# A change to a kernel

A Trainium2 kernel in raw Bass. Each change is traced through the code before it is run; then its result is given, and at the end why.

## The inputs

From the reference program:

~~~python
kernel_name = 'mk_macaron_d4_jaxref_r8_9ecdd6'
~~~

The reference program's inputs, by name, type and shape:

~~~text
L0_attn_x: float32 [4, 512, 128]
L0_attn_wq: float32 [128, 128]
L0_attn_bq: float32 [128]
L0_attn_wu: float32 [128, 128]
L0_attn_bu: float32 [128]
L0_ffn_router_w: float32 [128, 8]
L0_ffn_w0_kernel: float32 [8, 128, 688]
L0_ffn_w1_kernel: float32 [8, 128, 688]
L0_ffn_wo_kernel: float32 [8, 688, 128]
L1_attn_attention_mask: int32 [4, 512]
L1_attn_Wk: float32 [128, 128]
L1_attn_bk: float32 [128]
L1_attn_Wka: float32 [128, 128]
L1_attn_bka: float32 [128]
L1_attn_Wv: float32 [128, 128]
L1_attn_bv: float32 [128]
L1_attn_gamma: float32 [128]
L1_attn_beta: float32 [128]
L1_ffn_w1_w: float32 [512, 128]
L1_ffn_w1_s: float32 [512]
L1_ffn_w2_w: float32 [512, 128]
L1_ffn_w2_s: float32 [512]
L1_ffn_h1_w: float32 [512, 512]
L1_ffn_h1_s: float32 [512]
L1_ffn_h2_w: float32 [512, 512]
L1_ffn_h2_s: float32 [512]
L1_ffn_w3_w: float32 [128, 512]
L1_ffn_w3_s: float32 [128]
L2_attn_Wq: float32 [128, 128]
L2_attn_bq: float32 [128]
L2_attn_Wk: float32 [128, 128]
L2_attn_bk: float32 [128]
L2_attn_Wv: float32 [128, 128]
L2_attn_bv: float32 [128]
L2_attn_Wo: float32 [128, 128]
L2_attn_bo: float32 [128]
L2_ffn_Wr: float32 [128, 8]
L2_ffn_br: float32 [8]
L2_ffn_W_up: float32 [4, 128, 341]
L2_ffn_b_up: float32 [4, 341]
L2_ffn_W_down: float32 [8, 341, 128]
L2_ffn_b_down: float32 [8, 128]
L3_attn_w_q: float32 [128, 128]
L3_attn_w_k: float32 [128, 128]
L3_attn_w_v: float32 [128, 128]
L3_attn_w_o: float32 [128, 128]
L3_ffn_Wr: float32 [128, 8]
L3_ffn_br: float32 [8]
L3_ffn_W1: float32 [8, 128, 512]
L3_ffn_b1: float32 [8, 512]
L3_ffn_W2: float32 [8, 512, 256]
L3_ffn_b2: float32 [8, 256]
L3_ffn_W3: float32 [8, 256, 128]
L3_ffn_b3: float32 [8, 128]
~~~

## The kernel

This version passes the check below. Parts that the changes do not touch are left out, as marked.

~~~python
from contextlib import ExitStack
import numpy as np
import concourse.bass as bass
from concourse import mybir
ALU = mybir.AluOpType
ACT = mybir.ActivationFunctionType
F32 = mybir.dt.float32
BF16 = mybir.dt.bfloat16
F32R = mybir.dt.float32r
I32 = mybir.dt.int32
U32 = mybir.dt.uint32
X = mybir.AxisListType.X
EPS = 1e-5
NT = 16
CHUNKS = 4
FH = 688
L0T = [(i * 128, min(128, FH - i * 128)) for i in range(6)]
FM = 341
L2T = [(0, 128), (128, 128), (256, 85)]
LAST = 12
class Signal:
    def __init__(self, sem):
        self.sem, self.n, self.value, self.counted = sem, 0, {}, False
    def tick(self, *key):
        self.n += 1
        self.value[key] = self.n
        return self.sem, 1
    def land(self, *key):
        self.n += 16
        self.value[key] = self.n
        return self.sem, 16
    def at(self, *key):
        return self.sem, self.value[key] if self.counted else 1
    def now(self):
        return self.sem, self.n
class Queue:
    def __init__(self, e, counting=False):
        self.e, self.passed, self.counting = e, {}, counting
    def wait_ge(self, sem, value):
        if value and self.passed.get(sem.name, 0) < value:
            self.passed[sem.name] = value
            self.e.wait_ge(sem, value)
class Counting:
    def __getattr__(self, name):
        return lambda *a, **k: self
class Stage:
    def __init__(self, pe, act, dve, pool, sp, banks=None, free=None):
# ... lines 48 to 58 stand in the diff
def mm3(e, o, l, r, start=True, stop=True):
    e.matmul(o, l[0], r[0], start=start, stop=False)
    e.matmul(o, l[0], r[1], start=False, stop=False)
    return e.matmul(o, l[1], r[0], start=False, stop=stop)
def build(nc, ins, out):
    ctx = ExitStack()
    with ctx:
        signals = []
        def signal(name):
            signals.append(Signal(ctx.enter_context(nc.semaphore(name))))
            return signals[-1]
        sb = lambda n, s, d=F32: ctx.enter_context(nc.sbuf_tensor(n, s, d))
        wide = [ctx.enter_context(nc.psum_tensor(f"bank{i}", [128, 1024], F32))[:, :] for i in range(4)]
        bank = [wide[i // 2][:, i % 2 * 512:i % 2 * 512 + 512] for i in range(8)]
# ... lines 73 to 76 left out
        XN, XNr = zip(*[pair(f"xn{i}", [128, NT, 128]) for i in range(2)])
        XT, XTr = zip(*[pair(f"xT{i}", [128, 2048]) for i in range(2)])
# ... lines 79 to 84 left out
        mem = {"n": 0, "used": [], "tensors": {}}
        def take(name, n, dt=F32):
            size = -(-n * (2 if dt == BF16 else 4) // 64) * 64
# ... lines 88 to 95 left out
        def twin(name, n):
            a = take(name, n)
            mem["n"] += 1
            return a, nc.alloc_sbuf_tensor_at(f"{name}l{mem['n']}", [128, n], F32R, offset=mem["used"][-1][0])[:, :]
        def fine(name, n):
            return take(name + "h", n, F32R), take(name + "l", n, F32R)
        def part(pair, *at):
            return [z[at] for z in pair]
        def cF(name):
            a, b = CF_AT[name]
            return cf[:, a:b]
# ... lines 107 to 110 left out
        identb, tri, onesb = cB("ident"), cB("tri"), cB("ones")
        te3 = lambda z: z.rearrange("p (t e) -> p t e", e=8)
# ... lines 113 to 117 left out
        pre_in = [signal("pre_in0"), signal("pre_in1")]
        step, steppool = signal("dve_step"), signal("pool_step")
# ... lines 120 to 122 left out
        feat, xt_set, route_mm, logits = (signal(n) for n in ("feat", "xt_set", "route_mm", "logits"))
        exp_set = signal("exp_set")
        w_hi, w_set, w_lo, x_hi, x_set, x_lo = (signal(n) for n in ("w_hi", "w_set", "w_lo", "x_hi", "x_set", "x_lo"))
        mask_set, rank, slot_set, one_hot, dispatched = (signal(n) for n in ("mask_set", "rank", "slot_set", "one_hot", "dispatched"))
        up_done, gelu_set, down_done, y_done = (signal(n) for n in ("up_done", "gelu_set", "down_done", "y_done"))
        def transpose(e, o, i):
            p = i.shape[0]
            return e.transpose(o, i, ident[0:p, 0:p] if i.dtype == F32 else identb[0:p, 0:p])
# ... lines 131 to 175 left out
        def finish_pe(q, m, c, stage, pre):
            if m < LAST:
                if c == 3:
                    pre.pe(q)
                if m != 4 and c >= 2:
                    features_pe(q, m, c - 2, stage)
        def finish_act(q, m, c, stage, pre):
            if m < LAST:
                if c == 3:
                    pre.act(q)
                if m != 4 and c >= 2:
                    features_act(q, m, c - 2, stage)
                    pre.halve_act(q, c - 2)
        def finish_dve(q, m, c, pre, ready=None):
            if m < LAST:
                if c == 3:
                    pre.dve(q)
                if c > 0:
                    norm_dve(q, m, c - 1)
                q.wait_ge(*(ready or xsum.at(m, c)))
                stats_dve(q, m, c, x, var)
# ... lines 197 to 285 left out
            def halve_act(q, c):
                q.wait_ge(*xn_set.at(m, c))
                q.e.copy(part(hi, c), part(xn, c)).then_inc(*x_hi.tick(m, c))
            def halve_pool(q, c):
                q.wait_ge(*x_hi.at(m, c))
                q.e.tensor_tensor(part(lo, c), part(xn, c), part(hi, c).bitcast(F32), ALU.subtract).then_inc(*x_lo.tick(m, c))
            return Pre(sp, (hi, lo), route=rw, halve_act=halve_act, halve_pool=halve_pool)
        def l0_ffn(n, pre, prepare):
# ... lines 294 to 476 left out
                def up(i, f):
                    fn = L0T[f][1]
                    if 6 * i + f >= 4:
                        q.wait_ge(*hid_set.at(n, *divmod(6 * i + f - 4, 6)))
                    q.wait_ge(*up_done.at(n, i, f))
                    e.activation(qr[(6 * i + f) % 4][0:fn, :], up_bank(i, f)[0][0:fn, :], ACT.Gelu_apprx_tanh, bias=0.0,
                                 scale=1.0).then_inc(*gelu_set.tick(n, i, f))
                def down(i):
                    if i >= 4:
                        q.wait_ge(*turned.at(n, "eo", i // 2 - 2, 1))
                    q.wait_ge(*down_done.at(n, i))
                    e.copy(eoT[i // 2 % 2].rearrange("p (g s c) -> p g s c", g=8, s=2)[:, :, i % 2, :],
                           bank[6].rearrange("p (g c) -> p g c", g=8)).then_inc(*eo_set.tick(n, i))
# ... lines 490 to 527 left out
                def chain(a):
                    a.then_inc(*step.tick())
                    q.wait_ge(*step.now())
# ... lines 531 to 571 left out
                def low(i, f):
                    fn, r = L0T[f][1], ring(i, f)
                    q.wait_ge(*hid_hi.at(n, i, f))
                    e.tensor_tensor(hid[1][r][0:fn, :], qr[(6 * i + f) % 4][0:fn, :], hid[0][r][0:fn, :].bitcast(F32),
                                    ALU.subtract).then_inc(*hid_set.tick(n, i, f))
# ... lines 577 to 630 left out
            def pool(q):
                e = q.e
                def split_in(i, k):
                    w, low = w_in[i % 3][k]
                    q.wait_ge(*w_hi.at(n, i, k))
                    e.tensor_tensor(low, w, wh[i % 2][k].bitcast(F32), ALU.subtract).then_inc(*w_lo.tick(n, i, k))
                def split_out(i):
                    w, low = w_out[i % 2]
# ... lines 639 to 642 left out
                def high(i, f):
                    fn = L0T[f][1]
# ... lines 645 to 666 left out
            def sp(q):
                e = q.e
                def load_in(i):
# ... lines 670 to 673 left out
                    w0, w1 = (ins[f"L0_ffn_w{k}_kernel"][i] for k in range(2))
# ... lines 675 to 677 left out
                def load_out(i):
                    if i >= 2:
                        q.wait_ge(*down_done.at(n, i - 2))
# ... lines 681 to 691 left out
                q.wait_ge(*down_done.at(n, 7))
# ... lines 693 to 695 left out
                nxt.late(q)
            def free(q, what):
                if what == "logits":
                    q.wait_ge(*gates_set.at(n, 3, 1))
                else:
                    q.wait_ge(*(mul_set.at(n, 7, 5) if what < 2 else xt_set.at(m, what - 2)))
            stage = Stage(pe, act, dve, pool, sp, {0: 4, 1: 5, 2: 4, 3: 5, "logits": 6}, free)
            return stage, nxt
# ... lines 704 to 714 stand in the diff
                for s in ("w1", "w2"):
                    e.dma_start(raw[s], ins[s + "T"]).then_inc(*pre_in[m % 2].land(m))
                for s in ("h1", "h2"):
                    e.dma_start(v4(raw[s]), ins[s + "T"].rearrange("(k p) n -> p k n", p=128)).then_inc(*pre_in[m % 2].land(m))
                for i, s in enumerate(("w1_s", "w2_s", "h1_s", "h2_s")):
                    e.dma_start(sc[:, i, :], ins[s]).then_inc(*pre_in[m % 2].land(m))
                e.dma_start(v4(w3), ins["w3T"].rearrange("(k p) n -> p k n", p=128)).then_inc(*pre_in[m % 2].land(m))
                e.dma_start(s3, ins["L1_ffn_w3_s"].partition_broadcast(128)).then_inc(*pre_in[m % 2].land(m))
            def act(q):
                q.wait_ge(*pre_in[m % 2].at(m))
                for s in raw:
                    q.e.copy(W[s][0], raw[s]).then_inc(*w_hi.tick(m, s))
            def dve(q):
                q.wait_ge(*pre_in[m % 2].at(m))
# ... lines 729 to 748 stand in the diff
            uses = []
            for s, c in steps:
                uses += [(k, c, f) for f in range(4) for k in (("a", "b") if s == "up" else (s,))]
            place, before = turns(uses, 6)
            quick = [(s, c, f) for s, c in steps if s in ("up", "h1") for f in range(4)]
            q_at, q_before = turns(quick, 3)
            refills = [(s, c) for s, c in steps if s in ("up", "h1")]
            h_at, h_before = turns(refills, 3)
            wcol = lambda s, o: part(W[s], slice(None), slice(o, o + 128))
            hcol = lambda i, k: part(hr[i], slice(None), slice(k * 512, (k + 1) * 512))
            gone = {"a": gelu_set, "b": l1_q, "h1": gelu_set, "h2": gelu_set, "down": step}
            def pe(q):
                e = q.e
                def claim(use):
                    if before[use]:
                        q.wait_ge(*gone[before[use][0]].at(n, *before[use]))
                    return bank[place[use]]
                def up(c):
                    q.wait_ge(*w_set.at(n, "w2"))
                    q.wait_ge(*x_set.at(n, c))
                    for f in range(4):
                        p = claim(("a", c, f))
                        mm3(e, p, wcol("w1", f * 128), xx[c % 2]).then_inc(*up_done.tick(n, c, f))
                        p = claim(("b", c, f))
                        mm3(e, p, wcol("w2", f * 128), xx[c % 2]).then_inc(*l1_b.tick(n, c, f))
# ... lines 774 to 782 left out
                def down(c):
# ... lines 784 to 797 left out
            def act(q):
# ... lines 799 to 803 left out
                def claim(s, c, f):
                    b = q_before[s, c, f]
                    if b:
                        q.wait_ge(*(l1_h if b[0] == "up" else l1_g).at(n, *b[1:]))
                    return tr[q_at[s, c, f]]
# ... lines 809 to 823 left out
                def h1(c):
# ... lines 825 to 831 left out
                def h2(c):
# ... lines 833 to 848 left out
            def dve(q):
# ... lines 850 to 856 left out
                def up(c):
                    for f in range(4):
# ... lines 859 to 861 left out
                        e.scalar_tensor_tensor(t, bank[place["b", c, f]], sc[:, 1, f:f + 1], t, ALU.mult, ALU.mult).then_inc(*l1_q.tick(n, "b", c, f))
# ... lines 863 to 867 left out
                def h1(c):
# ... lines 869 to 871 left out
                def down(c):
                    for j in range(4):
# ... lines 874 to 876 left out
                        e.scalar_tensor_tensor(y, bank[place["down", c, j]][:, 0:128], 0.5, s3, ALU.mult, ALU.mult).then_inc(*step.tick(n, "down", c, j))
                        q.wait_ge(*step.now())
                        e.tensor_tensor(x[:, t, :], x[:, t, :], y, ALU.add).then_inc(*xsum.tick(*tile_key(m, t)))
                    finish_dve(q, m, c, nxt)
                q.wait_ge(*pre_in[n % 2].at(n))
                halve_x(0)
                for s, c in steps:
                    if s == "up":
                        up(c)
                    elif s == "h1":
                        h1(c)
# ... lines 888 to 897 stand in the diff
                nxt.late(q)
            def free(q, what):
                if what == "logits":
                    q.wait_ge(*xsum.at(m, 3))
                elif what >= 2:
                    q.wait_ge(*xt_set.at(m, what - 2))
# ... lines 904 to 907 left out
        def pre_l1_attn(m):
            wk, wka, wv, cols = take("wk", 128), take("wka", 128), take("wv", 128), take("cols", 5)
            vals, kw, kk = (take(s, 2048) for s in ("vals", "kw", "kk"))
            keys = [take("keys", 512) for _ in range(2)]
            xn, xT = XN[m % 2], XT[m % 2]
# ... lines 913 to 923 left out
            def claim(q, use):
                b = before[use]
                if b:
                    q.wait_ge(*{"x": w4_xt, "k": key_set, "v": key_set, "w": key_set, "o": xsum}[b[0]].at(
                        *((m + 1, b[1]) if b[0] == "o" else b)))
                return bank[place[use]]
# ... lines 930 to 970 left out
            def act(q):
                project_act(q, 0)
            def dve(q):
                q.wait_ge(*pre_in[m % 2].at(m))
                q.e.tensor_scalar(cols[:, 3:4], cols[:, 3:4], 128 ** -0.5, None, ALU.mult).then_inc(*step.tick("bias"))
                turn_dve(q, 0)
# ... lines 977 to 980 left out
        def l1_attn(n, pre, prepare):
            m = n + 1
            xn = XN[n % 2]
            cols, vals, kw, kk, place, claim, turn_pe, turn_dve, project_pe, project_act, project_pool = pre.buf
            cum, pr = take("cum", 2048), take("pr", 2048)
            nxt = prepare(m)
            ones = cF("onesrow")
# ... lines 988 to 1002 left out
            def act(q):
                for c in range(CHUNKS):
                    if c + 1 < CHUNKS:
                        project_act(q, c + 1)
                    if c > 0:
                        finish_act(q, m, c - 1, stage, nxt)
                finish_act(q, m, CHUNKS - 1, stage, nxt)
# ... lines 1010 to 1038 left out
            def pool(q):
                for c in range(CHUNKS):
                    if c + 1 < CHUNKS:
                        project_pool(q, c + 1)
                    if c > 0:
                        finish_pool(q, m, c - 1, nxt)
                finish_pool(q, m, CHUNKS - 1, nxt)
            def sp(q):
                nxt.sp(q)
                for c in range(CHUNKS):
                    finish_sp(q, m, c)
                nxt.late(q)
            def free(q, what):
                if what != "logits" and what >= 2:
# ... lines 1053 to 1239 stand in the diff
                    a.then_inc(*step.tick())
                    q.wait_ge(*step.now())
                q.wait_ge(*logits.at(n))
                q.wait_ge(*pre_in[n % 2].at(n))
                lg = te3(lg_sb[:, :])
                chain(e.tensor_tensor(tmp, lg, wrb.unsqueeze(1).to_broadcast([128, NT, 8]), ALU.add))
                router_dve(q, n, tmp, raw, tmp, mx)
                chain(e.memset(sel[0][:, 3, :], 0.0))
                r4 = raw.unsqueeze(1).to_broadcast([128, 3, NT, 8])
                for s, bit in enumerate(bits):
                    now, lo = sel[s % 2], sel[s % 2][:, 3, :]
                    for j in range(3):
                        a = e.tensor_scalar(cand[:, j, :].bitcast(I32), lo.bitcast(I32), (j + 1) << bit, None, ALU.bitwise_or)
                    chain(a)
                    e.tensor_tensor(cmpb.rearrange("p (j t e) -> p j t e", j=3, e=8), r4, cand.unsqueeze(2).to_broadcast([128, 3, NT, 8]),
                                    ALU.is_ge).then_inc(*found.tick(n, s))
                    q.wait_ge(*counted.at(n, s))
                    chain(e.tensor_reduce(cnt.rearrange("p (j e) -> p j e", e=8),
                                          bank[3][:, 0:384].rearrange("p (j t e) -> p j e t", j=3, e=8), X, ALU.add))
# ... lines 1259 to 1328 stand in the diff
                nxt.late(q)
            def free(q, what):
                if what == "logits":
                    q.wait_ge(*gelu_set.at(n, 15, 2))
                else:
                    q.wait_ge(*(gelu_set.at(n, 15, 2) if what < 2 else xt_set.at(m, what - 2)))
            stage = Stage(pe, act, dve, pool, sp, {0: 0, 1: 1, 2: 0, 3: 1, "logits": 2}, free)
            return stage, nxt
        pr_mm, pr_q, pr_k, pr_v, pr_eq, pr_ek, pr_bias = (signal("lin_" + n) for n in ("mm", "q", "k", "v", "eq", "ek", "bias"))
# ... lines 1338 to 1351 left out
        def l2_attn(n, pre, prepare):
            m = n + 1
            xT = XT[n % 2]
# ... lines 1355 to 1369 left out
            def pe(q):
                e = q.e
                def claim(use):
                    b = before[use]
                    if b:
                        q.wait_ge(*gone[b[0]].at(*((m, b[1]) if b[0] == "out" else (b[1],))))
                    return bank[place[use]]
# ... lines 1377 to 1469 left out
            def pool(q):
# ... lines 1471 to 1477 left out
                    q.wait_ge(*pre_in[n % 2].at(n))
                    e.tensor_tensor(xc, xc, bc4(bob), ALU.add).then_inc(*pr_bias.tick(c))
                project(0)
# ... lines 1481 to 1486 stand in the diff
            def sp(q):
                nxt.sp(q)
                for c in range(CHUNKS):
                    finish_sp(q, m, c)
                nxt.late(q)
            def free(q, what):
                if what == "logits":
                    q.wait_ge(*xsum.at(m, 3))
                elif what >= 2:
                    q.wait_ge(*xt_set.at(m, what - 2))
# ... lines 1497 to 1506 left out
        def pre_l3(m):
            wr, wrb = take("wr", 8), take("wrb", 8)
            def sp(q):
                q.e.dma_start(wr, ins["L3_ffn_Wr"]).then_inc(*pre_in[m % 2].land(m))
                q.e.dma_start(wrb, ins["L3_ffn_br"].partition_broadcast(128)).then_inc(*pre_in[m % 2].land(m))
            return Pre(sp, wrb, route=wr)
        def l3_ffn(n, pre, prepare):
            m = n + 1
            NTL, EARLY = 15, 2
            xn, wrb = XN[n % 2], pre.buf
# ... lines 1517 to 1520 left out
            tmp, mask, mh, wi, cmp8 = (te3(take(s, 128)) for s in ("tmp", "mask", "mh", "wi", "cmp"))
            mx, vm, te, slf, here = (take(s, 16) for s in ("mx", "vm", "te", "slf", "here"))
            mb = take("mb", 128, BF16)
            tot, ahead = take("tot", 128), take("ahead", 128)
# ... lines 1525 to 1535 left out
            et = lambda z: z.rearrange("p (e t) -> p e t", e=8)
# ... lines 1537 to 1547 left out
            def claim(q, use):
                b = before[use]
                if b:
                    q.wait_ge(*gone[b[0]].at(n, *b[1:]))
                return place[use]
            def pe(q):
# ... lines 1554 to 1578 left out
                def down(i):
# ... lines 1580 to 1588 left out
                def last(i):
# ... lines 1590 to 1647 left out
                def chain(a):
                    a.then_inc(*step.tick())
                    q.wait_ge(*step.now())
# ... lines 1651 to 1661 left out
                chain(e.tensor_tensor_scan(cum, cF("onesrow")[:, 0:8], n8, 0.0, ALU.mult, ALU.add))
# ... lines 1663 to 1704 left out
                    e.tensor_tensor(yr[i % 2], place["last", i, 0][:, 0:256].rearrange("p (h n) -> p h n", h=2),
                                    wb[i % 4][4].unsqueeze(1).to_broadcast([128, 2, 128]), ALU.add).then_inc(*l3_y.tick(n, i, 0))
# ... lines 1707 to 1814 left out
            def act(q):
                q.wait_ge(*qk_mm.at(m, 0))
                q.e.activation(full, bank[7], ACT.Identity, bias=bcol, scale=1.0).then_inc(*qk_full.tick(m, 0))
                q.wait_ge(*qk_rem.at(m, 0))
                q.e.copy(parts[1], rem).then_inc(*qk_second.tick(m, 0))
                q.wait_ge(*qk_rest.at(m, 0))
                q.e.copy(parts[2], rem).then_inc(*qk_third.tick(m, 0))
# ... lines 1822 to 2337 left out
        nxt = first_pre = prepare(0)
# ... lines 2339 to 2442 left out
    for part in range(3):
# ... lines 2444 to 2448 left out
        at, o = {}, 0
# ... lines 2450 to 2456 left out
    for part in range(3):
# ... lines 2458 to 2472 left out
def kernel(**inputs):
# ... lines 2474 to 2482 left out
    for f, (f0, fn) in enumerate(L2T):
# ... lines 2484 to 2489 left out
    ins = {n: nc.dram_tensor(f"in_{n}", a.shape, mybir.dt.from_np(a.dtype), kind="ExternalInput").ap()
           for n, a in arrays.items()}
    ins["scratch"] = nc.dram_tensor("scratch", (2, 16, 24, 2048), BF16, kind="Internal").ap()
    ins["sorted_x"] = nc.dram_tensor("sorted_x", (3840, 128), F32, kind="Internal").ap()
    ins["sorted_y"] = nc.dram_tensor("sorted_y", (3840, 128), F32, kind="Internal").ap()
# ... lines 2495 to 2498 left out
~~~

## The check

Each version is built for the chip and then run in the instruction-level simulator with its race detector on. The run must end, and the outputs must be finite and agree with the reference within bounds. A version can fail by a data race, a semaphore race, a deadlock, NaN or inf, wrong values, a read of memory that it has not written, or a refusal by the build. The simulator fills memory that was never written with NaN and refuses most reads of bytes that still belong to an earlier tile.

## Change 1, to the kernel above

~~~diff
--- before.py
+++ after.py
@@ -48,11 +48,11 @@
         self.pe, self.act, self.dve, self.pool, self.sp = pe, act, dve, pool, sp
         self.banks, self.free = banks, free
 class Pre:
-    def __init__(self, sp, buf, pe=None, act=None, dve=None, pool=None, late=None, route=None, halve_act=None, halve_pool=None):
+    def __init__(self, sp, buf, pe=None, act=None, dve=None, pool=None, late=None, route=None, early=None, halve_act=None, halve_pool=None):
         nothing = lambda q: None
         none = lambda q, c: None
         self.sp, self.buf, self.route = sp, buf, route
-        self.halve_act, self.halve_pool = halve_act or none, halve_pool or none
+        self.early, self.halve_act, self.halve_pool = (f or none for f in (early, halve_act, halve_pool))
         self.pe, self.act, self.dve, self.pool, self.late = (f or nothing for f in (pe, act, dve, pool, late))
 def turns(uses, n):
     return ({u: i % n for i, u in enumerate(uses)}, {u: uses[i - n] if i >= n else None for i, u in enumerate(uses)})
@@ -704,11 +704,11 @@
         l1_b, l1_q, l1_h_hi, l1_h = (signal(n) for n in ("l1_b", "l1_q", "l1_h_hi", "l1_h"))
         l1_mid, l1_g_hi, l1_g = (signal(n) for n in ("l1_mid", "l1_g_hi", "l1_g"))
         def pre_l1(m):
-            n0 = len(mem["used"])
-            raw = {"w1": take("w1raw", 512), "w2": take("w2raw", 512), "h1": take("h1raw", 2048), "h2": take("h2raw", 2048)}
-            passing = mem["used"][n0:]
             w3, sc, s3 = take("w3_", 512), take("sc", 16).rearrange("p (a f) -> p a f", a=4), take("s3_", 128)
-            W = {s: fine(s + "_", 512 if s[0] == "w" else 2048) for s in raw}
+            size = {"w1": 512, "w2": 512, "h1": 2048, "h2": 2048}
+            both = {s: twin(s + "_", size[s]) for s in size}
+            raw = {s: both[s][0] for s in size}
+            W = {s: (take(s + "h", size[s], F32R), both[s][1]) for s in size}
             v4 = lambda z: z.rearrange("p (k n) -> p k n", k=4)
             def sp(q):
                 e = q.e
@@ -729,20 +729,17 @@
                 for s in raw:
                     q.wait_ge(*w_hi.at(m, s))
                     q.e.tensor_tensor(W[s][1], raw[s], W[s][0].bitcast(F32), ALU.subtract).then_inc(*w_set.tick(m, s))
-            return Pre(sp, (v4(w3), sc, s3, W, passing), act=act, dve=dve)
+            return Pre(sp, (v4(w3), sc, s3, W), act=act, dve=dve)
         def l1_ffn(n, pre, prepare):
             m = n + 1
             xT = XT[n % 2]
-            w3, sc, s3, W, passing = pre.buf
+            w3, sc, s3, W = pre.buf
             xx = [fine("xx", 512) for _ in range(2)]
             hr = [fine("h", 2048) for _ in range(3)]
             tr = [take("q", 512) for _ in range(3)]
             last = [take("g", 2048).rearrange("p (k n) -> p k n", k=4) for _ in range(2)]
             tmp = take("tmp", 512)
-            kept = mem["used"]
-            mem["used"] = [u for u in kept if u not in passing]
             nxt = prepare(m)
-            mem["used"] = kept
             steps = [("up", 0), ("h1", 0)]
             for c in range(CHUNKS):
                 steps += [("up", c + 1)] * (c + 1 < CHUNKS) + [("h2", c)] + [("h1", c + 1)] * (c + 1 < CHUNKS) + [("down", c)]
@@ -888,10 +885,11 @@
                     elif s == "down":
                         down(c)
             def pool(q):
+                for k in range(4):
+                    nxt.early(q, k)
                 for c in range(CHUNKS):
                     finish_pool(q, m, c, nxt)
             def sp(q):
-                q.wait_ge(*w_set.at(n, "h2"))
                 nxt.sp(q)
                 for c in range(CHUNKS):
                     finish_sp(q, m, c)
@@ -1053,187 +1051,150 @@
                     q.wait_ge(*xt_set.at(m, what - 2))
             stage = Stage(pe, act, dve, pool, sp, {0: 6, 1: 7, 2: 6, 3: 7, "logits": 5}, free)
             return stage, nxt
-        wd_load = signal("wd_load")
-        l2_x = signal("l2_x")
-        l2_m_hi, l2_m_first, l2_m_top, l2_m_end = (signal(n) for n in ("l2_m_hi", "l2_m_first", "l2_m_top", "l2_m_end"))
-        found, counted, gate_set, gate_turn, gate_row = (signal(n) for n in ("found", "counted", "gate_set", "gate_turn", "gate_row"))
-        biased, l2_add = signal("biased"), signal("l2_add")
+        l2_m_hi, l2_m_lo, l2_y = (signal(n) for n in ("l2_m_hi", "l2_m_lo", "l2_y"))
+        found, counted, gate_set = (signal(n) for n in ("found", "counted", "gate_set"))
+        l2_add = signal("l2_add")
         def pre_l2(m):
-            wr, wrb, wu = take("wr", 8), take("wrb", 8), take("wu", 4 * FM)
+            wr, wrb = take("wr", 8), take("wrb", 8)
             bu = take("bu", 12).rearrange("p (g f) -> p g f", g=4)
-            whu = fine("wu", 4 * FM)
+            wu, wul = twin("wu", 4 * FM)
+            wd, wdl = twin("wd", 3 * 8 * 128)
+            wuh, wdh = take("wuh", 4 * FM, F32R), take("wdh", 3 * 8 * 128, F32R)
+            wdv = wd.rearrange("p (f e n) -> p f e n", f=3, e=8)
+            hi, lo = XNr[1 - m % 2], XTr[1 - m % 2]
+            cut = lambda z, c: z[:, c * 512:(c + 1) * 512]
             def sp(q):
                 e = q.e
+                e.dma_start(wu.rearrange("p (g f) -> p g f", g=4), ins["L2_ffn_W_up"].rearrange("g p f -> p g f")).then_inc(*pre_in[m % 2].land(m))
+                for i in range(8):
+                    e.dma_start(wdv[:, 0:2, i, :], ins["L2_ffn_W_down"][i, 0:256].rearrange("(f p) n -> p f n", p=128)).then_inc(*pre_in[m % 2].land(m))
+                e.dma_start(wdv[0:85, 2, :, :], ins["L2_ffn_W_down"][:, 256:FM].rearrange("e p n -> p e n")).then_inc(*pre_in[m % 2].land(m))
+                e.dma_start(wdv[85:86, 2, :, :], ins["L2_ffn_b_down"].rearrange("(a e) n -> a e n", a=1)).then_inc(*pre_in[m % 2].land(m))
                 e.dma_start(wr, ins["L2_ffn_Wr"]).then_inc(*pre_in[m % 2].land(m))
                 e.dma_start(wrb, ins["L2_ffn_br"].partition_broadcast(128)).then_inc(*pre_in[m % 2].land(m))
-                e.dma_start(wu.rearrange("p (g f) -> p g f", g=4), ins["L2_ffn_W_up"].rearrange("g p f -> p g f")).then_inc(*pre_in[m % 2].land(m))
                 e.dma_start(bu[:, :, :], ins["bup"]).then_inc(*pre_in[m % 2].land(m))
-            def act(q):
+            def early(q, k):
+                e = q.e
                 q.wait_ge(*pre_in[m % 2].at(m))
-                q.e.copy(whu[0], wu).then_inc(*w_hi.tick(m))
-            def dve(q):
-                q.wait_ge(*w_hi.at(m))
-                q.e.tensor_tensor(whu[1], wu, whu[0].bitcast(F32), ALU.subtract).then_inc(*w_set.tick(m))
-            return Pre(sp, (wrb, bu, whu), act=act, dve=dve, route=wr)
+                if k == 0:
+                    e.tensor_copy(wuh, wu).then_inc(*w_lo.tick(m, "up high"))
+                    q.wait_ge(*w_lo.now())
+                    e.tensor_tensor(wul, wu, wuh.bitcast(F32), ALU.subtract).then_inc(*w_lo.tick(m, "up"))
+                else:
+                    r, o = slice(0, 128 if k < 3 else 86), slice((k - 1) * 1024, k * 1024)
+                    e.tensor_copy(wdh[r, o], wd[r, o]).then_inc(*w_lo.tick(m, "down high", k))
+                    q.wait_ge(*w_lo.now())
+                    e.tensor_tensor(wdl[r, o], wd[r, o], wdh[r, o].bitcast(F32), ALU.subtract).then_inc(*w_lo.tick(m, "down", k))
+            def halve_act(q, c):
+                q.wait_ge(*xt_set.at(m, c))
+                q.e.copy(cut(hi, c), cut(XT[m % 2], c)).then_inc(*x_hi.tick(m, c))
+            def halve_pool(q, c):
+                q.wait_ge(*x_hi.at(m, c))
+                q.e.tensor_tensor(cut(lo, c), cut(XT[m % 2], c), cut(hi, c).bitcast(F32), ALU.subtract).then_inc(*x_lo.tick(m, c))
+            return Pre(sp, (wrb, bu, (wuh, wul), (wdh, wdl), (hi, lo)), route=wr, early=early, halve_act=halve_act, halve_pool=halve_pool)
         def l2_ffn(n, pre, prepare):
             m = n + 1
-            xn, xT = XN[n % 2], XT[n % 2]
-            wrb, bu, whu = pre.buf
-            wd = take("wd", 3 * 8 * 128)
-            passing = mem["used"][-1:]
-            wdv = wd.rearrange("p (f e n) -> p f e n", f=3, e=8)
-            bd = take("bd", 128)
-            raw, tmp, eq, gt, gate = (te3(take(s, 128)) for s in ("raw", "tmp", "eq", "gt", "gate"))
+            SAVED = 11
+            wrb, bu, whu, whd, xs = pre.buf
+            raw, tmp, gate = (te3(take(s, 128)) for s in ("raw", "tmp", "gate"))
             mx, cnt, need = take("mx", 16), take("cnt", 24), take("need", 8)
             cmpb = take("cmp", 384, BF16)
-            whd = fine("wd", 3 * 8 * 128)
-            xx = [fine("xx", 512) for _ in range(2)]
-            mid = [take("mid", 3 * 512) for _ in range(10)]
-            hl = [fine("mid", 3 * 512) for _ in range(2)]
+            mid = [take("mid", 3 * 512) for _ in range(2)]
+            hl = [fine("mid", 3 * 512) for _ in range(3)]
+            ysb = [take("ysb", 1024) for _ in range(SAVED)]
             sel = [take("sel", 32).rearrange("p (j e) -> p j e", e=8) for _ in range(2)]
             cand = take("cand", 24).rearrange("p (j e) -> p j e", e=8)
             tot, ahead = take("tot", 128), take("ahead", 128)
-            gT = xn[:, :, :].rearrange("p t n -> p (t n)")
-            kept = mem["used"]
-            mem["used"] = [u for u in kept if u not in passing]
             nxt = prepare(m)
-            mem["used"] = kept
             cmp_t = lambda o: cmpb[:, o:o + 128].rearrange("p (t e) -> p t e", e=8)
             b8 = lambda z: z.unsqueeze(1).to_broadcast([128, NT, 8])
             bits = list(range(28, -1, -2))
+            rows = lambda f: 128 if f < 2 else 85
             ups = [(i, f) for i in range(16) for f in range(3)]
             up_at = {u: k for k, u in enumerate(ups)}
-            ups_in = [ups[2 * s:2 * s + 2] for s in range(15)]
-            ups_at = [ups[30 + 3 * i:33 + 3 * i] for i in range(6)]
-            outs = []
+            order, counts, since = [("up", *u) for u in ups[0:6]], 0, 9.0
             for i in range(16):
                 for j in range(4):
-                    outs += ([("b", i, j)] if i % 4 == 1 else []) + [("y", i, j)]
-            y_at, y_before = turns(outs, 5)
-            y_bank = lambda u: bank[(6, 7, 3, 4, 5)[y_at[u]]]
-            def up_pe(q, i, f):
-                e, c, g = q.e, i // 4, i % 4
-                f0, fn = L2T[f]
-                k = up_at[i, f]
-                q.wait_ge(*l2_x.at(n, c))
-                q.wait_ge(*w_set.at(n))
-                if k >= 3:
-                    q.wait_ge(*gelu_set.at(n, *ups[k - 3]))
-                mm3(e, bank[k % 3][0:fn, :], part(whu, slice(None), slice(g * FM + f0, g * FM + f0 + fn)), xx[c % 2]).then_inc(*up_done.tick(n, i, f))
-            def up_act(q, i, f):
-                c, g = i // 4, i % 4
-                if g == 0 and f == 0 and c + 1 < CHUNKS:
-                    halve_x_act(q, c + 1)
-                fn = L2T[f][1]
-                if i >= 10:
-                    q.wait_ge(*(l2_m_first if i < 12 else l2_m_top).at(n, i - 10))
-                    q.wait_ge(*l2_m_end.at(n, i - 10))
-                q.wait_ge(*up_done.at(n, i, f))
-                q.wait_ge(*pre_in[n % 2].at(n))
-                q.e.activation(mid[i % 10][0:fn, f * 512:(f + 1) * 512], bank[up_at[i, f] % 3][0:fn, :], ACT.Silu,
-                               bias=bu[0:fn, g, f:f + 1]).then_inc(*gelu_set.tick(n, i, f))
-            def halve_x_act(q, c):
-                if c >= 2:
-                    q.wait_ge(*up_done.at(n, 4 * c - 5, 2))
-                q.e.copy(xx[c % 2][0], xT[:, c * 512:(c + 1) * 512]).then_inc(*x_hi.tick(n, c))
-            def halve_x_pool(q, c):
-                q.wait_ge(*x_hi.at(n, c))
-                q.e.tensor_tensor(xx[c % 2][1], xT[:, c * 512:(c + 1) * 512], xx[c % 2][0].bitcast(F32), ALU.subtract).then_inc(*l2_x.tick(n, c))
-            def halve_mid_act(q, i):
-                h, s = hl[i % 2][0], mid[i % 10]
-                if i >= 2:
-                    q.wait_ge(*down_done.at(n, i - 2, 3))
-                q.wait_ge(*gelu_set.at(n, i, 2))
-                q.e.copy(h[:, 0:1024], s[:, 0:1024]).then_inc(*l2_m_hi.tick(n, i, 0))
-                q.e.copy(h[0:85, 1024:], s[0:85, 1024:]).then_inc(*l2_m_hi.tick(n, i, 1))
-            def halve_mid(q, i, rows, cut, k, done):
-                h, l = hl[i % 2]
-                q.wait_ge(*l2_m_hi.at(n, i, k))
-                q.e.tensor_tensor(l[rows, cut], mid[i % 10][rows, cut], h[rows, cut].bitcast(F32), ALU.subtract).then_inc(*done.tick(n, i))
-            def halve_top(q, i):
-                halve_mid(q, i, slice(0, 128), slice(0, 1024), 0, l2_m_first if i < 2 else l2_m_top)
-            def halve_end(q, i):
-                halve_mid(q, i, slice(0, 85), slice(1024, 1536), 1, l2_m_end)
-            def down_rows(i):
-                return slice(0, 128 if i < 4 else 85), slice(i * 512, (i + 1) * 512)
+                    for item, size in [(("down", i, j), 1.25)] + ([(("up", i + 2, j), 0.7)] if i + 2 < 16 and j < 3 else []):
+                        if since > 2.6 and counts < 16:
+                            order.append(("count", counts, 0))
+                            counts, since = counts + 1, 0.0
+                        order.append(item)
+                        since += size
+                order.append(("end", i, 0))
+            y_bank = lambda i, p: bank[4 + (2 * i + p) % 4]
             def pe(q):
                 e = q.e
-                def count(s, cols):
+                def count(s):
                     q.wait_ge(*found.at(n, s))
-                    e.matmul(bank[3][:, 0:cols], onesb, cmpb[:, 0:cols], start=True, stop=True).then_inc(*counted.tick(n, s))
-                for s in range(15):
-                    count(s, 384)
-                    for u in ups_in[s]:
-                        up_pe(q, *u)
-                count(15, 128)
-                q.wait_ge(*found.at(n, "ties"))
-                e.matmul(bank[4][:, 0:128], tri, cmpb[:, 128:256], start=True, stop=True)
-                e.matmul(bank[5][:, 0:128], onesb, cmpb[:, 128:256], start=True, stop=True).then_inc(*counted.tick(n, "ties"))
-                def claim(use):
-                    b = y_before[use]
-                    if b:
-                        q.wait_ge(*l2_add.at(n, *b))
-                    return y_bank(use)
-                for i in range(16):
-                    c, g = i // 4, i % 4
-                    q.wait_ge(*(l2_m_first if i < 2 else l2_m_top).at(n, i))
-                    q.wait_ge(*l2_m_end.at(n, i))
-                    q.wait_ge(*w_lo.at(n))
-                    for j in range(4):
-                        t = 4 * c + j
-                        if (i, j) == (0, 3):
-                            q.wait_ge(*gate_set.at(n))
-                            for k in range(CHUNKS):
-                                p = bank[4 + k % 2]
-                                if k >= 2:
-                                    q.wait_ge(*gate_row.at(n, k - 2))
-                                for z in range(4):
-                                    a = transpose(e, p[0:8, z * 128:(z + 1) * 128], gate[:, 4 * k + z, :])
-                                a.then_inc(*gate_turn.tick(n, k))
-                        if g == 1:
-                            p = claim(("b", i, j))
-                            q.wait_ge(*gate_row.at(n, 3))
-                            e.matmul(p[:, 0:128], gT[0:8, t * 128:(t + 1) * 128], bd[0:8, :], start=True, stop=True).then_inc(*biased.tick(n, i, j))
-                        p = claim(("y", i, j))
-                        if (i, j) == (0, 2):
-                            q.wait_ge(*found.at(n, "last"))
-                        if (i, j) == (0, 3) or (i, j) == (1, 0):
-                            q.wait_ge(*gate_row.at(n, 3))
-                        for f, (f0, fn) in enumerate(L2T):
-                            o, w = f * 512 + j * 128, f * 1024 + g * 256
-                            a = mm3(e, p[:, 0:256], part(hl[i % 2], slice(0, fn), slice(o, o + 128)), part(whd, slice(0, fn), slice(w, w + 256)),
-                                    start=(f == 0), stop=(f == 2))
-                        a.then_inc(*down_done.tick(n, i, j))
-                    if i < 6:
-                        for u in ups_at[i]:
-                            up_pe(q, *u)
-                    if g == 3:
-                        finish_pe(q, m, c, stage, nxt)
+                    if s < 15:
+                        a = e.matmul(bank[3][:, 0:384], onesb, cmpb[:, 0:384], start=True, stop=True)
+                    else:
+                        e.matmul(bank[3][:, 0:256], onesb, cmpb[:, 0:256], start=True, stop=True)
+                        a = e.matmul(bank[3][:, 256:384], tri, cmpb[:, 128:256], start=True, stop=True)
+                    a.then_inc(*counted.tick(n, s))
+                def up(i, f):
+                    g, k = i % 4, up_at[i, f]
+                    o, fn = g * FM + L2T[f][0], rows(f)
+                    cut = slice(i // 4 * 512, i // 4 * 512 + 512)
+                    q.wait_ge(*x_lo.at(n, i // 4))
+                    q.wait_ge(*w_lo.at(n, "up"))
+                    if k >= 3:
+                        q.wait_ge(*gelu_set.at(n, *ups[k - 3]))
+                    mm3(e, bank[k % 3][0:fn, :], part(whu, slice(None), slice(o, o + fn)),
+                        part(xs, slice(None), cut)).then_inc(*up_done.tick(n, i, f))
+                def down(i, j):
+                    p = y_bank(i, j // 2)[:, j % 2 * 256:j % 2 * 256 + 256]
+                    if j % 2 == 0 and i >= 2:
+                        q.wait_ge(*(l2_y.at(n, i - 2, j // 2) if i - 2 < SAVED else l2_add.at(n, i - 2, 1, j + 1)))
+                    for f in range(3):
+                        fn = rows(f) + (f == 2)
+                        o, w = f * 512 + j * 128, f * 1024 + i % 4 * 256
+                        q.wait_ge(*l2_m_lo.at(n, i, f))
+                        q.wait_ge(*w_lo.at(n, "down", f + 1))
+                        a = mm3(e, p, part(hl[i % 3], slice(0, fn), slice(o, o + 128)), part(whd, slice(0, fn), slice(w, w + 256)),
+                                start=(f == 0), stop=(f == 2))
+                    a.then_inc(*down_done.tick(n, i, j))
+                for s, i, k in order:
+                    if s == "count":
+                        count(i)
+                    elif s == "up":
+                        up(i, k)
+                    elif s == "down":
+                        down(i, k)
+                    elif i == 13:
+                        for c in range(3):
+                            finish_pe(q, m, c, stage, nxt)
+                finish_pe(q, m, 3, stage, nxt)
             def act(q):
                 e = q.e
                 router_act(q, n, tmp)
-                halve_x_act(q, 0)
-                for s in range(15):
-                    for u in ups_in[s]:
-                        up_act(q, *u)
-                    if 4 <= s < 10:
-                        r, o = down_rows(s - 4)
-                        q.wait_ge(*wd_load.at(n))
-                        e.copy(whd[0][r, o], wd[r, o]).then_inc(*w_hi.tick(n, s - 4))
-                    if s in (10, 12):
-                        halve_mid_act(q, s // 2 - 5)
-                for i in range(16):
-                    if i == 0:
-                        for k in range(CHUNKS):
-                            q.wait_ge(*gate_turn.at(n, k))
-                            e.copy(gT[0:8, k * 512:(k + 1) * 512], bank[4 + k % 2][0:8, :]).then_inc(*gate_row.tick(n, k))
-                    if i < 6:
-                        for u in ups_at[i]:
-                            up_act(q, *u)
-                    if i + 2 < 16:
-                        halve_mid_act(q, i + 2)
-                    if i % 4 == 3:
-                        finish_act(q, m, i // 4, stage, nxt)
+                for h, l in hl:
+                    e.copy(h[64:128, 1024:1536], cF("onesrow")[64:128, :]).then_inc(*l2_m_hi.tick(n, "ones"))
+                def up(i, f):
+                    fn, o = rows(f), slice(f * 512, (f + 1) * 512)
+                    z = mid[i % 2][0:fn, o]
+                    if i >= 2:
+                        q.wait_ge(*l2_m_lo.at(n, i - 2, f))
+                    q.wait_ge(*up_done.at(n, i, f))
+                    e.activation(z, bank[up_at[i, f] % 3][0:fn, :], ACT.Silu, bias=bu[0:fn, i % 4, f:f + 1]).then_inc(*gelu_set.tick(n, i, f))
+                    if i >= 3:
+                        q.wait_ge(*down_done.at(n, i - 3, 3))
+                    q.wait_ge(*l2_m_hi.at(n, "ones"))
+                    q.wait_ge(*gelu_set.now())
+                    e.copy(hl[i % 3][0][0:fn, o], z).then_inc(*l2_m_hi.tick(n, i, f))
+                def save(i, p):
+                    q.wait_ge(*down_done.at(n, i, 2 * p + 1))
+                    e.copy(ysb[i][:, p * 512:(p + 1) * 512], y_bank(i, p)).then_inc(*l2_y.tick(n, i, p))
+                for s, i, k in order:
+                    if s == "up":
+                        up(i, k)
+                    elif s == "down" and k % 2 == 1 and i < SAVED:
+                        save(i, k // 2)
+                    elif s == "end" and i == 13:
+                        for c in range(3):
+                            finish_act(q, m, c, stage, nxt)
+                finish_act(q, m, 3, stage, nxt)
             def dve(q):
                 e = q.e
                 def chain(a):
@@ -1259,70 +1220,55 @@
                     chain(e.scalar_tensor_tensor(now[:, 0:3, :], cnt.rearrange("p (j e) -> p j e", e=8), 256.0, cand, ALU.is_ge, ALU.mult))
                     chain(e.tensor_reduce(sel[1 - s % 2][:, 3, :], now.rearrange("p j e -> p e j"), X, ALU.max))
                 lo = sel[1][:, 3, :]
-                chain(e.tensor_tensor(gt, raw, b8(lo), ALU.is_gt))
-                chain(e.tensor_tensor(eq, raw, b8(lo), ALU.is_equal))
-                e.tensor_copy(cmp_t(0), gt).then_inc(*found.tick(n, 15))
-                e.tensor_copy(cmp_t(128), eq).then_inc(*found.tick(n, "ties"))
+                gt, eq = cmp_t(0), cmp_t(128)
+                e.tensor_tensor(gt, raw, b8(lo), ALU.is_gt)
+                e.tensor_tensor(eq, raw, b8(lo), ALU.is_equal).then_inc(*found.tick(n, 15))
                 q.wait_ge(*counted.at(n, 15))
+                et = lambda z: z.rearrange("p (e t) -> p e t", e=8)
+                chain(e.tensor_copy(et(tot), bank[3][:, 128:256].rearrange("p (t e) -> p e t", e=8)))
                 chain(e.tensor_reduce(cnt[:, 0:8], bank[3][:, 0:128].rearrange("p (t e) -> p e t", e=8), X, ALU.add))
-                e.tensor_scalar(need, cnt[:, 0:8], -1.0, 256.0, ALU.mult, ALU.add).then_inc(*found.tick(n, "last"))
-                q.wait_ge(*counted.at(n, "ties"))
-                et = lambda z: z.rearrange("p (e t) -> p e t", e=8)
-                chain(e.tensor_copy(et(tot), bank[5][:, 0:128].rearrange("p (t e) -> p e t", e=8)))
+                e.tensor_scalar(need, cnt[:, 0:8], -1.0, 256.0, ALU.mult, ALU.add)
                 chain(e.tensor_tensor_scan(ahead, cF("scanreset"), tot, 0.0, ALU.mult, ALU.add))
                 chain(e.tensor_tensor(ahead, ahead, tot, ALU.subtract))
-                chain(e.tensor_tensor(tmp, te3(bank[4][:, 0:128]), ahead.rearrange("p (e t) -> p t e", e=8), ALU.add))
-                q.wait_ge(*found.now())
+                chain(e.tensor_tensor(tmp, te3(bank[3][:, 256:384]), ahead.rearrange("p (e t) -> p t e", e=8), ALU.add))
                 chain(e.tensor_tensor(tmp, tmp, b8(need), ALU.is_lt))
                 chain(e.tensor_tensor(tmp, tmp, eq, ALU.mult))
-                chain(e.tensor_tensor(gt, gt, tmp, ALU.add))
-                e.scalar_tensor_tensor(gate, gt, 0.5, raw, ALU.mult, ALU.mult).then_inc(*gate_set.tick(n))
-                q.wait_ge(*gate_set.now())
+                chain(e.tensor_tensor(tmp, gt, tmp, ALU.add))
+                chain(e.scalar_tensor_tensor(gate, tmp, 0.5, raw, ALU.mult, ALU.mult))
                 for i in range(16):
                     c, g = i // 4, i % 4
-                    for j in range(4):
-                        t = 4 * c + j
-                        if g == 1:
-                            q.wait_ge(*biased.at(n, i, j))
-                            e.tensor_tensor(x[:, t, :], x[:, t, :], y_bank(("b", i, j))[:, 0:128], ALU.add).then_inc(*l2_add.tick(n, "b", i, j))
-                            q.wait_ge(*l2_add.now())
-                        q.wait_ge(*down_done.at(n, i, j))
-                        p = y_bank(("y", i, j))
-                        chain(e.scalar_tensor_tensor(x[:, t, :], p[:, 0:128], gate[:, t, 2 * g:2 * g + 1], x[:, t, :], ALU.mult, ALU.add))
-                        a = e.scalar_tensor_tensor(x[:, t, :], p[:, 128:256], gate[:, t, 2 * g + 1:2 * g + 2], x[:, t, :], ALU.mult, ALU.add)
-                        a.then_inc(*l2_add.tick(n, "y", i, j))
-                    if i + 2 < 16:
-                        halve_top(q, i + 2)
+                    for h in range(2):
+                        for j in range(4):
+                            t = 4 * c + j
+                            y = ysb[i][:, j * 256:(j + 1) * 256] if i < SAVED else y_bank(i, j // 2)[:, j % 2 * 256:j % 2 * 256 + 256]
+                            if h == 0:
+                                q.wait_ge(*(l2_y.at(n, i, j // 2) if i < SAVED else down_done.at(n, i, j)))
+                            if h == 1 or g > 0:
+                                q.wait_ge(*l2_add.at(n, i - 1 + h, 1 - h, j))
+                            e.scalar_tensor_tensor(x[:, t, :], y[:, h * 128:h * 128 + 128], gate[:, t, 2 * g + h:2 * g + h + 1], x[:, t, :],
+                                                   ALU.mult, ALU.add).then_inc(*l2_add.tick(n, i, h, j))
                     if g == 3:
-                        finish_dve(q, m, c, nxt, ready=l2_add.at(n, "y", i, 3))
+                        finish_dve(q, m, c, nxt, ready=l2_add.at(n, i, 1, 3))
             def pool(q):
                 e = q.e
-                halve_x_pool(q, 0)
-                for s in range(15):
-                    if any(i % 4 == 0 and f == 0 and i // 4 + 1 < CHUNKS for i, f in ups_in[s]):
-                        halve_x_pool(q, [i // 4 + 1 for i, f in ups_in[s] if i % 4 == 0 and f == 0][0])
-                    if 4 <= s < 10:
-                        r, o = down_rows(s - 4)
-                        q.wait_ge(*w_hi.at(n, s - 4))
-                        a = e.tensor_tensor(whd[1][r, o], wd[r, o], whd[0][r, o].bitcast(F32), ALU.subtract)
-                        a.then_inc(*(w_lo.tick(n) if s == 9 else steppool.tick()))
-                    if s in (10, 12):
-                        halve_top(q, s // 2 - 5)
-                        halve_end(q, s // 2 - 5)
-                for i in range(16):
-                    if i < 6 and any(k % 4 == 0 and f == 0 and k // 4 + 1 < CHUNKS for k, f in ups_at[i]):
-                        halve_x_pool(q, [k // 4 + 1 for k, f in ups_at[i] if k % 4 == 0 and f == 0][0])
-                    if i + 2 < 16:
-                        halve_end(q, i + 2)
-                    if i % 4 == 3:
-                        finish_pool(q, m, i // 4, nxt)
+                for k in range(3):
+                    q.wait_ge(*l2_m_hi.at(n, "ones"))
+                    o = slice(1024, 1536)
+                    e.tensor_tensor(hl[k][1][64:128, o], cF("onesrow")[64:128, :], cF("onesrow")[64:128, :], ALU.subtract).then_inc(*steppool.tick())
+                q.wait_ge(*steppool.now())
+                def low(i, f):
+                    fn, o = rows(f), slice(f * 512, (f + 1) * 512)
+                    h, l = hl[i % 3]
+                    q.wait_ge(*l2_m_hi.at(n, i, f))
+                    e.tensor_tensor(l[0:fn, o], mid[i % 2][0:fn, o], h[0:fn, o].bitcast(F32), ALU.subtract).then_inc(*l2_m_lo.tick(n, i, f))
+                for s, i, k in order:
+                    if s == "up":
+                        low(i, k)
+                    elif s == "end" and i in (9, 11, 13):
+                        finish_pool(q, m, (i - 9) // 2, nxt)
+                finish_pool(q, m, 3, nxt)
             def sp(q):
-                e = q.e
-                for i in range(8):
-                    e.dma_start(wdv[:, 0:2, i, :], ins["L2_ffn_W_down"][i, 0:256].rearrange("(f p) n -> p f n", p=128)).then_inc(*wd_load.land(n))
-                e.dma_start(wdv[0:85, 2, :, :], ins["L2_ffn_W_down"][:, 256:FM].rearrange("e p n -> p e n")).then_inc(*wd_load.land(n))
-                e.dma_start(bd[0:8, :], ins["L2_ffn_b_down"]).then_inc(*wd_load.land(n))
-                q.wait_ge(*w_lo.at(n))
+                q.wait_ge(*found.at(n, 0))
                 nxt.sp(q)
                 for c in range(CHUNKS):
                     finish_sp(q, m, c)
@@ -1481,6 +1427,7 @@
                 for c in range(CHUNKS):
                     if c + 1 < CHUNKS:
                         project(c + 1)
+                    nxt.early(q, c)
                     if c > 0:
                         finish_pool(q, m, c - 1, nxt)
                 finish_pool(q, m, CHUNKS - 1, nxt)
~~~

### Trace

1. Hunks in order.
- `Pre`: adds hook `early(q, k)`.
- `pre_l1`: `raw` and `W[s][1]` become one `twin` (F32 name plus F32R alias over the same bytes); `passing` is dropped.
- `l1_ffn`: `mem["used"]` trimming removed; Pool calls `nxt.early(q, 0..3)` first; SP loses `w_set.at(n,"h2")`.
- `pre_l2`: also loads `wd`, with `b_down` in partition 85; `early` splits the weights on Pool (`w_lo`); `hi, lo = XNr[1-m%2], XTr[1-m%2]` filled by `halve_act`/`halve_pool` (`x_hi`, `x_lo`).
- `l2_ffn`: new `order`; up in banks 0-2, count in bank 3, y in banks 4-7; `mid` ×2, `hl` ×3, `ysb` ×11; signals `l2_m_hi`, `l2_m_lo`, `l2_y`, `l2_add`.
- `l2_ffn.dve`: `gt`, `eq` live in BF16 `cmpb`; chains dropped; new accumulate loop.
- `l2_ffn.sp`: waits `found.at(n,0)`.
- `l2_attn.pool`: `nxt.early(q, c)`.

2. Shapes of `hi`, `lo`. `XN, XNr = zip(*[pair(f"xn{i}", [128, NT, 128]) ...` passes a three-dimensional shape; for `XT, XTr` it is `[128, 2048]`. `cut = lambda z, c: z[:, c*512:(c+1)*512]`. For `lo` and `XT[m%2]` this is a [128,512] slice. For `hi = XNr[...]`, is it? The removed line `gT = xn[:, :, :].rearrange("p t n -> p (t n)")` shows `XN` itself is [128,16,128]. If `XNr` had the same shape, `cut(hi,0)` would ask 0:512 of an axis of 16, and `part(xs, slice(None), cut)` in `up` would do the same. The earlier L0 helper uses `part(hi, c)` with its own local `part`, which does not show the shape. The definition of `pair` (lines 73-76) is left out, so whether the F32R alias is flat cannot be decided here. The question stays open.

3. The `order` list. Start: ups (0,0..2),(1,0..2); `since=9.0`. i=0: count0, down00 (1.25), up20 (1.95), down01 (3.2), count1, up21 (0.7), down02 (1.95), up22 (2.65), count2, down03 (1.25), end. i=1: down10 (2.5), up30 (3.2), count3, down11, up31, down12 (3.2), count4, up32, down13 (1.95). Roughly two or three counts fall per i, so count15 comes near i=6-7. Each i up to 13 adds 7.1, total about 109; 16 counts need about 16×3.2=51, so all are issued. DVE's `counted.at(n,15)` exists.

4. Deadlock through y banks? PE `down(i,0)` waits `l2_y(i-2,0)` for i-2<11, that is i≤12; ACT `save` needs only `down_done`. For i=13: `l2_add.at(n,11,1,1)` for j=0, `(11,1,3)` for j=2; DVE reaches that after `counted(15)`, already issued by i≈7. No cycle there.
ACT `up(i,f)` waits `down_done(i-3,3)`; up(3,0) sits after down(1,0), and down(0,3) is earlier on PE. ACT `up(2,0)` waits `l2_m_lo(0,0)`, from Pool after `l2_m_hi(0,0)`. PE `up` k≥3 waits `gelu_set(k-3)`, earlier in ACT's order. All point backwards.

5. Finish hooks. Pool at end 9 calls `finish_pool(c=0)` (body left out), presumably tied to DVE's `finish_dve` c=0/1. DVE finish c=0 follows i=3, needing `l2_y(3,·)`; c=1 follows i=7; c=2 follows i=11 needing `down_done(11,3)`. Pool at end 9 has already issued low up to (11,2); at end 11 up to (13,2); at end 13 up to (15,2). Down(11) needs low(11,·), issued before end 9's block. PE at end 13 runs finish c=0..2: `features_pe(m,0)` with `stage.free` on `gelu_set(15,2)`, issued during i=13. It needs normalised chunk 0, from `norm_dve(m,0)` in finish c=1. That needs nothing after down(13). Banks 0,1,2 are used there, disjoint from 3-7.

6. PSUM bank sharing. `p = y_bank(i, j//2)[:, j%2*256:...]`: j=0 and j=1 share a bank, as do j=2 and j=3. The `start=True` of j=1 clears the bits, but group j=0 is already finished; the Trainium skill, page PSUM — Partial Sum Buffer, states that bits, not data, are cleared. For i<11 the reader is `save`, after `down_done(i,2p+1)`, so both halves are complete.
For i≥11 DVE reads PSUM directly: h=0, j=0 waits only `down_done.at(n,i,0)` and reads `y_bank(i,0)[:,0:128]`, while PE `down(i,1)` writes columns 256:512 of the same bank. Is `down(i,1)` ordered against that read? On PE j=1 has no bank wait (`if j % 2 == 0`), only `l2_m_lo`/`w_lo`, already passed. On DVE, the waits before (11,0,0): `l2_add(10,1,0)`, its own; `l2_y(10,1)`, which implies `down_done(10,3)` only. Nothing implies `down_done(11,1)`. i=11: bank 4+(22%4)=6, all four quadrants. The same page says two engines on one bank and quadrant collide even at disjoint columns. DVE trails PE while it catches up after the top-k search, but no semaphore orders them; at i=13 PE waits on `l2_add(11,1,1)`, so DVE is close behind and at i=13..15 real overlap is likely. This is an unordered bank conflict, repeated for j=2 against j=3. The old code gave every y its own bank.

7. Bank 3. count(s+1) waits `found(s+1)`, ticked after the chained reduce of round s. At s=15, `found(15)` follows the chained sel reduce. Two `start=True` matmuls write disjoint columns, no accumulation. DVE reads after `counted(15)`. `cmpb` overwrite by `gt` follows `counted(14)`. Ordered.

8. Dropped chains on DVE. `gt` is unchained, but `eq` after it ticks `found(15)`, and DVE passes `counted(15)` afterwards; `gt` read by PE relies on in-order completion of the DVE queue. `need` is unchained, followed by the chained scan, and read three chained ops later. In the accumulate loop h=1 waits `l2_add(i,0,j)`; h=0, g>0 waits `l2_add(i-1,1,j)`. Read-after-write on `x` is covered.

9. Ones row. ACT writes `h[64:128,1024:1536]`=1; `l2_m_hi.at(n,"ones")` holds the last of three ticks. Pool zeroes `l` rows 64:128 and waits `steppool.now()`. Later copies cover rows 0:85, so row 85 keeps 1/0; `wd` row 85 holds the bias, split with r=0:86. down f=2 reads 86 rows, all written. The bias is thus gated along with y, as `gT·bd` did. Width of `onesrow` is left out.

10. Twins. DVE in `pre_l1` writes `W[s][1]` in place over `raw[s]` after `w_hi(m,s)`, so ACT's read is finished. In `early`, the in-place subtract follows `w_lo.now()`. Same access pattern in and out. `early` waits `pre_in.at(m)`, the final landing value. Removing `w_set(h2)` goes with `passing`, since the next stage no longer reuses those bytes. The first writes to `XNr/XTr[1-m%2]` (chunks 0 and 1) come at finish c≥2 of the previous stage; whether that stage's readers of `XT[n%2]` are done depends on left-out lines. `xn_set` of the next norm into `XN[m%2]` (= `hi`) against late `up` reads: `norm_dve(m,0)` follows i=7, chunk 0 of `hi` last read by up(3,2), earlier; chunk c is normalised after i=4c+7 (chunk 3 after i=15), ups of chunk c end at 4c+3. Ordered via `down_done`.

11. Space: `mid` 12 KiB, `hl` 36, `ysb` 44, weights about 35 KiB; previously about 60+24+8+36+11. No growth; the total cannot be formed.

12. Ranking. Step 2 could give a build refusal, but rests on unseen `pair`. Step 6 is shown by printed lines: DVE's read of bank 6 at (11,0,0) against PE's `down(11,1)` lacks any ordering, and likewise through i=15. The forecast is a PSUM bank conflict, subject to the detector treating disjoint columns of a bank as a conflict.

Verdict before the run: it fails with a data race (chance of passing: 27 in 100).

### Result

The version failed with a data race.

~~~text
PsumBankConflict: PSUM bank conflict (core 0): DVE READ(bank3) and the earlier PE WRITE(bank3) both use PSUM bank 6, partitions 0-31, and nothing orders them: the earlier instruction is PE instruction #4403 and engine DVE is only synchronized with PE instructions through #4391.
Prior Instruction I-18605 :  PE Matmult out=[dt.float32@bank3_set+256:[[1024, 128], [1, 256]]] in=[dt.float32r@wdh242_294_set+2816:[[3072, 86], [1, 256]], dt.float32r@midl257_309_set+1152:[[1536, 86], [1, 128]]] start_tensor_calc=False stop_tensor_calc=True tile_size=(128, 128) tile_position=(0, 0)  update:S[down_done]++1
Current Instruction I-9989 : DVE TensorScalarPtr wait:S[l2_add]>=85 out=[dt.float32@x_set+1024:[[2048, 128], [1, 128]]] in=[dt.float32@bank3_set:[[1024, 128], [1, 128]], dt.float32@gate245_297_set+70:[[128, 128], [1, 1]], dt.float32@x_set+1024:[[2048, 128], [1, 128]]] op0=AluOpType.mult reverse0=False op1=AluOpType.add reverse1=False apply_transpose=False is_tensor_scalar_addr=False is_scalar_tensor_tensor=True is_tensor_tensor_scan=False negate_second_output=False  update:S[l2_add]++1
~~~

## Trying a fix

Step 6 of the trace found it. `bank3_set` at offset 0 is bank 6; the PE write at +256 is `down(11, 1)`, and `x_set+1024`, `gate`+70 is DVE's add (11, 0, 0). It waits for `down_done.at(n, i, j)` alone, so it must wait for the bank's odd-j group.

~~~diff
--- before.py
+++ after.py
@@ -1243,5 +1243,5 @@
                             y = ysb[i][:, j * 256:(j + 1) * 256] if i < SAVED else y_bank(i, j // 2)[:, j % 2 * 256:j % 2 * 256 + 256]
                             if h == 0:
-                                q.wait_ge(*(l2_y.at(n, i, j // 2) if i < SAVED else down_done.at(n, i, j)))
+                                q.wait_ge(*(l2_y.at(n, i, j // 2) if i < SAVED else down_done.at(n, i, j // 2 * 2 + 1)))
                             if h == 1 or g > 0:
                                 q.wait_ge(*l2_add.at(n, i - 1 + h, 1 - h, j))
~~~

For i from 11 to 15, DVE now touches a bank only after both of its groups are complete, and for i from 13 PE reuses the bank of i - 2 only after `l2_add.at(n, i - 2, 1, j + 1)`, its last reader. Nothing that `down(i, 1)` or `down(i, 3)` waits for needs DVE's adds of the same i, so no cycle arises. No space or tick count changes. The risk is a hidden fault in the next stage's first bank uses or in left-out finish code. Chance of passing: 70 in 100.

The patched version passed the check.

The run confirms the patch, though not on a chip. It cures the fault. For even j from i = 11 on, DVE gives up starting its add while PE still fills the bank's other half, which the bank rule forbids anyway; for odd j the wait is unchanged. "It must wait" is too strong: a separate bank for each y would also do.

## Why change 1 failed

The Trainium skill, page PSUM — Partial Sum Buffer, gives the rule: two engines on one bank and quadrant collide even at disjoint columns. A chip would be harmed when they overlap: status 1004, wrong reads (not run). The earlier kernel gave each y its own bank through `y_bank(use)`, and below `SAVED` the `save` copy waits for the second group, `2 * p + 1`.

The trace in hindsight. Step 6 decided it. Step 11 is wrong in one number: the last term of "60+24+8+36+11" leaves out the raw `wu`; with the pair `whu` the old up weights took 3·1364·4 bytes, about 16 KiB, so the old sum is about 144 KiB. Its new figures hold (weights 2·1364·4 + 2·3072·4 bytes, about 35 KiB; 127 KiB in all), and so does "No growth" for this stage. The runs settle step 2 (the build accepted `cut(hi, c)`), step 11 (space fits) and the doubt of step 12 about disjoint columns. Steps 2, 5, 9 and 10 rested on left-out lines; the patched version keeps that code and passes.

To carry over. When a change packs two matmul groups into one PSUM bank and the same quadrants, and ScalarE or VectorE reads there, check that the read is ordered against the writes of both groups, not only against the group whose columns it reads: either the reader waits for the later group, or the later group waits for the reader. Check each branch of a conditional wait separately, here the one taken from `SAVED` on.
